# A change to a kernel

A Trainium2 kernel in raw Bass. Each change is traced through the code before it is run; then its result is given, and at the end why.

## The inputs

From the reference program:

~~~python
kernel_name = 'mk_gnn_resnorm_d1_gnn_r8_930787'
_drawn_inputs = setup_inputs
def setup_inputs(seed: int=0):
    np.random.seed(seed)
    _w = jnp.asarray
    def _rec_inputs():
        import jax
        import jax.numpy as jnp
        _gk = jax.random.key(seed)
        x = -0.0003713 + 1 * jax.random.normal(jax.random.fold_in(_gk, 1), (6250, 128), jnp.float32)
        _s = jax.random.randint(jax.random.fold_in(_gk, 2), (100000,), 0, 6250, jnp.int32)
        _d = jax.random.randint(jax.random.fold_in(_gk, 3), (100000,), 0, 6250, jnp.int32)
        _loop = jnp.arange(6250, dtype=jnp.int32)
        src = jnp.concatenate([_s, _d, _loop])
        dst = jnp.concatenate([_d, _s, _loop])
        _o = jnp.argsort(dst, stable=True)
        src = src[_o]
        dst = dst[_o]
        edge_attr_128 = 0.000189758 + 1.00013 * jax.random.normal(jax.random.fold_in(_gk, 11), (206250, 128), jnp.float32)
        return (x, src, dst, edge_attr_128)
    x, src, dst, edge_attr_128 = _rec_inputs()
    def _L0_gnn_setup():
        import jax, jax.numpy as jnp
        import numpy as np
        EPS = 1e-05
        key = jax.random.key(seed)
        ks = jax.random.split(key, 10)
        N, E, D = (12500, 50000, 128)
        H = 2 * D
        x = jax.random.normal(ks[0], (N, D), dtype=jnp.float32)
        edge_index = jax.random.randint(ks[1], (2, E), 0, N, dtype=jnp.int64)
        edge_attr = jax.random.normal(ks[2], (E, D), dtype=jnp.float32)
        s = 1.0 / np.sqrt(D)
        W1 = jax.random.uniform(ks[3], (D, H), jnp.float32, -s, s)
        b1 = jnp.zeros((H,), jnp.float32)
        W2 = jax.random.uniform(ks[4], (H, D), jnp.float32, -1.0 / np.sqrt(H), 1.0 / np.sqrt(H))
        b2 = jnp.zeros((D,), jnp.float32)
        ln_w = jnp.ones((D,), jnp.float32)
        ln_b = jnp.zeros((D,), jnp.float32)
        gn_w = jnp.ones((D,), jnp.float32)
        gn_b = jnp.zeros((D,), jnp.float32)
        gn_ms = jnp.ones((D,), jnp.float32)
        return {'x': x, 'edge_index': edge_index, 'edge_attr': edge_attr, 'W1': W1, 'b1': b1, 'W2': W2, 'b2': b2, 'ln_w': ln_w, 'ln_b': ln_b, 'gn_w': gn_w, 'gn_b': gn_b, 'gn_ms': gn_ms}
    _L0_gnn_all = _L0_gnn_setup()
    _L0_gnn_in = {k: v for k, v in _L0_gnn_all.items() if k in ('W1', 'b1', 'W2', 'b2', 'ln_w', 'ln_b', 'gn_w', 'gn_b', 'gn_ms')}
    del _L0_gnn_all
    return {'x': x, 'src': src, 'dst': dst, 'edge_attr_128': edge_attr_128, 'L0_gnn_W1': _L0_gnn_in['W1'], 'L0_gnn_b1': _L0_gnn_in['b1'], 'L0_gnn_W2': _L0_gnn_in['W2'], 'L0_gnn_b2': _L0_gnn_in['b2'], 'L0_gnn_ln_w': _L0_gnn_in['ln_w'], 'L0_gnn_ln_b': _L0_gnn_in['ln_b'], 'L0_gnn_gn_w': _L0_gnn_in['gn_w'], 'L0_gnn_gn_b': _L0_gnn_in['gn_b'], 'L0_gnn_gn_ms': _L0_gnn_in['gn_ms']}
def setup_inputs(seed=0):
    import zlib
    import numpy as np
    out = dict(_drawn_inputs(seed))
    spreads = {'L0_gnn_b1': (0.0, 0.8),
     'L0_gnn_b2': (0.0, 0.8),
     'L0_gnn_ln_w': (1.0, 0.6),
     'L0_gnn_ln_b': (0.0, 0.8),
     'L0_gnn_gn_w': (1.0, 0.2),
     'L0_gnn_gn_b': (0.0, 0.1),
     'L0_gnn_gn_ms': (1.0, 0.2)}
    factors = {}
    for name, (base, spread) in spreads.items():
        noise = np.random.default_rng([zlib.crc32(name.encode()), seed]).standard_normal(out[name].shape)
        drawn = base * np.exp(spread * noise) if base else spread * noise
        out[name] = jnp.asarray(drawn.astype(out[name].dtype))
    for name, factor in factors.items():
        out[name] = (out[name] * factor).astype(out[name].dtype)
    return out
~~~

## The kernel

This version passes the check below. Parts that the changes do not touch are left out, as marked.

~~~python
from contextlib import ExitStack
import concourse.bass as bass
from concourse import mybir
ALU = mybir.AluOpType
ACT = mybir.ActivationFunctionType
F32 = mybir.dt.float32
F32R = mybir.dt.float32r
BF16 = mybir.dt.bfloat16
I32 = mybir.dt.int32
I16 = mybir.dt.int16
AX_X = mybir.AxisListType.X
P = 128
EPS = 1e-5
SUBS = 4
PER = 6
SUB = P * PER
GROUP = SUBS * SUB
WINDOW = P // SUBS
SPREAD = P
HALF = SUBS * PER // 2
HALVES = 4
PLACES = 4
GPC = 2
HPC = 2 * GPC
# ... lines 25 to 27 left out
G_WINDOW = 72
G_HALF = G_TILES // 2
PAIR = 2
STRIDE = 16
CHUNK = 250
PAIRS = CHUNK // PAIR
BATCH = 25
BATCHES = PAIRS // BATCH
BP = BATCH + 1
INTER = 2
BLOCKS_B = BP // INTER
MARKED = 3
BANK = 5
BANKS = PAIRS // BANK
BPB = BATCH // BANK
CREDIT = BPB + 1
RING = 3
# ... lines 45 to 51 stand in the diff
SEARCH = 13
PIECE = 7
OPS = 4
ACT_TILES = 2
BLOCK = 4
def gnn_kernel(nc, x, src, dst, edge_attr, W1, b1, W2, b2, ln_w, ln_b, gn_w, gn_b, gn_ms, out):
    N, D = x.shape
    E = src.shape[0]
    H = W1.shape[1]
    HC = H // P
    FULL = E // GROUP
    REST = E - FULL * GROUP
    REST_P = REST // PER
    GROUPS = FULL + 1
    G_FULL = E // G_GROUP
    G_REST_P, G_REST_E = (E - G_FULL * G_GROUP) // G_TILES, (E - G_FULL * G_GROUP) % G_TILES
    G_GROUPS = G_FULL + 1
# ... lines 69 to 74 stand in the diff
    assert CHUNKS * CHUNK == N and CHUNKS % 2 == 1 and LEAD > LEAD0 + 3
    PASSES = -(-N // G_WINDOW)
    NT = -(-N // P)
    LAST = N - (NT - 1) * P
    BLOCKS = (NT - 1) // BLOCK
    assert PIECE * (LEAD - 1) == NT
    assert BLOCKS * BLOCK == NT - 1 and BLOCKS % 2 == 0
    KEYS = PAIR * NT
    SPAN = 2 * P
    ET = E // SPAN
    SETS = -(-ET // P)
    NPAIR = N // PAIR
    ROWS = E // STRIDE + 1
    LISTED = (ROWS - 1) * STRIDE + P
    assert N <= 1 << DST_SHIFT and 0 < LISTED - E <= P and LISTED % STRIDE == 0 and (ET * SPAN + P) // STRIDE < ROWS and STRIDE == 1 << 4
    listed = nc.dram_tensor("listed", (LISTED,), I32, kind="Internal").ap()
    listed_rows = bass.AP(listed.tensor, 0, [[STRIDE, LISTED // STRIDE], [1, STRIDE]])
    with ExitStack() as ctx:
        def sb(name, shape, dt=F32):
            return ctx.enter_context(nc.sbuf_tensor(name, shape, dt))
# ... lines 95 to 105 left out
        pool_m = sb("pool_m", [P, max(2 * NT * D, MARKED * (LW + KW))], BF16)
        mark_lo = [pool_m[:, s * (LW + KW):s * (LW + KW) + LW].rearrange("p (b v r) -> p b v r", v=P, r=INTER)
                   for s in range(MARKED)]
        mark_key = [pool_m[:, s * (LW + KW) + LW:(s + 1) * (LW + KW)].rearrange("p (b v r) -> p b v r", v=KEYS, r=INTER)
                    for s in range(MARKED)]
        x_raw = pool_m[:, 0:2 * NT * D].bitcast(F32)
        xs = x_raw.rearrange("p (t d) -> p t d", d=D)
        behind = pool_m[:, 2 * NT * D:MARKED * (LW + KW)]
        below = behind[:, 0:BELOW * SEARCH * PAIRS].rearrange("p (s v) -> p s v", s=BELOW)
# ... lines 115 to 118 left out
        stats = behind_f[:, 10 * NT:10 * NT + 6 * CHUNKS].rearrange("p (c s) -> p c s", s=6)
# ... lines 120 to 124 left out
        rows_i = agg[:, 0:GROUP].bitcast(I32)
        rows_f = agg[:, 0:GROUP]
        src_rows = agg[:, GROUP:2 * GROUP].bitcast(I32)
        dst_cols = sb("dst_cols", [P, GROUPS, SUBS * PER], BF16)
        first_of = sb("first_of", [P, SUBS])
        first_gap = sb("first_gap", [P, SUBS])
        place_row = sb("place_row", [P, GROUPS])
        place = sb("place", [P, 2, SPREAD])
        slot_i = sb("slot_i", [P, 1], I32)
# ... lines 134 to 139 left out
        gelu = behind_f[:, 10 * NT + 6 * CHUNKS:10 * NT + 6 * CHUNKS + 2 * BLOCK * P].rearrange("p (u n) -> p u n", u=2)
        w1 = sb("w1", [P, H])
        w2 = sb("w2", [P, HC, D])
        b1c = sb("b1c", [P, HC])
        par = sb("par", [P, 6])
        B2, LNW, LNB, GNW, GNB, GNM = range(6)
        COVER = 14
# ... lines 147 to 160 stand in the diff
        begins = sb("begins", [P, SPAN], I32)
        near = begins[:, 0:P]
        first_wide = begins[:, P:2 * P].bitcast(F32).rearrange("p (s w) -> p s w", s=SUBS)
        iota_i = begins[:, 0:P]
        junk = sb("junk", [P, SPAN])
        lo_i = sb("lo_i", [P, P], I32)
        hi_i = sb("hi_i", [P, P], I32)
        node_i = junk[:, P:2 * P].bitcast(I32)
        no_edges = lo_i[0:1, :]
        lo_f = sb("lo_f", [P, P])
        node_f = sb("node_f", [P, P])
        covered = sb("covered", [P, CHUNKS + 1])
        turned_lo = sb("turned_lo", [P, BATCHES, BP], BF16)
        turned_key = sb("turned_key", [P, BATCHES, BP], BF16)
        ident = sb("ident", [P, P])
        ones = sb("ones", [P, P])
        ones_b = sb("ones_b", [P, 1], BF16)
        base_i = sb("base_i", [1, P], I32)
        wide = sb("wide", [P, 2])
        flag_i = sb("flag_i", [1, 1], I32)
# ... lines 181 to 186 left out
        banks = [psum(f"bank{i}", [P, 512]) for i in range(8)]
        cps = banks[0:RING]
        eps = [b[:, 0:D] for b in banks[3:5]]
        turned_sum = [b[:, D:D + SPREAD] for b in banks[3:5]]
        turn_ps, sps = banks[6], banks[7]
        KEY0, LO0 = 0, P
        zps = [banks[u][:, :].rearrange("p (k n) -> p k n", k=HC) for u in range(2)]
        hps = [banks[2], banks[3]]
        ops = [banks[4], sps, banks[0], banks[1]]
# ... lines 196 to 204 left out
        x_high = sem("x_high")
        x_split = sem("x_split")
        consts_ready = sem("consts_ready")
        setup = sem("setup")
# ... lines 209 to 211 left out
        agg_zeroed = sem("agg_zeroed")
# ... lines 213 to 223 left out
        tile_staged = sem("tile_staged")
        row_staged = sem("row_staged")
        gathers_begun = sem("gathers_begun")
        begins_loaded = sem("begins_loaded")
# ... lines 228 to 230 left out
        keys_turned = sem("keys_turned")
# ... lines 232 to 299 left out
        def _(sp):
            sp.wait_ge(rows_padded, 2)
            sp.dma_start(rows_i[0:EVEN, :], dst_full[0:EVEN, :]).then_inc(dst_loaded, 16)
            sp.dma_start(rows_i[EVEN:FULL, :], dst_full[EVEN:FULL, :]).then_inc(dst_loaded, 16)
            sp.dma_start(rows_i[FULL:GROUPS, 0:REST], dst_rest).then_inc(dst_loaded, 16)
# ... lines 305 to 313 left out
            sp.wait_ge(halves_free, 2 * FULL + 2)
# ... lines 315 to 329 left out
            with sp.If(sp.value_load(flag_i[0:1, 0:1], min_val=0, max_val=1) > 0):
                with sp.Fori(0, PASSES) as w:
                    with sp.Fori(0, G_FULL) as g:
# ... lines 333 to 345 left out
            with sp.Fori(0, BLOCKS // 2) as k:
                sp.wait_ge(out_ready, 2 * (BLOCK - ACT_TILES) * (k + 1))
                sp.wait_ge(act_out_ready, 2 * ACT_TILES * (k + 1))
                sp.dma_start(out_blocks[k, :, :, :], xs[:, bass.ds(k * (2 * BLOCK), 2 * BLOCK), :]
                             ).then_inc(out_stored, 16)
            sp.wait_ge(out_ready, NT - ACT_TILES * BLOCKS)
            sp.dma_start(out[(NT - 1) * P:N, :], xs[0:LAST, NT - 1, :]).then_inc(out_stored, 16)
            sp.wait_ge(out_stored, 16 * (BLOCKS // 2 + 1))
        @block.gpsimd
# ... lines 355 to 361 stand in the diff
            for at, to in ((0, half), (half, NPAIR + 7)):
                pool.iota(pair_row[:, at:to], [[1, to - at]], base=at, channel_multiplier=0,
                          allow_small_or_imprecise_dtypes=True).then_inc(pair_row_ready, 1)
            for s, places in ((halves_free, HALVES), (sums_copied, 3), (sums_turned, 3), (edges_added, 2),
                              (banks_done, CREDIT), (chunk_summed, 1), (chunk_added, 1)):
                pool.sem_inc(s, places)
            pool.wait_ge(turned, TURNS)
            pool.wait_ge(listed_stored, 64)
            pool.memset(agg[:, :], 0.0).then_inc(agg_zeroed, 1)
# ... lines 371 to 384 stand in the diff
                                        bass.IndirectOffsetOnAxis(row_slot[0:PAIRS, 0:1], 0)
                                        ).then_inc(near_loaded, 16)
            pool.wait_ge(mode_ready, 1)
            with pool.If(pool.value_load(flag_i[0:1, 0:1], min_val=0, max_val=1) > 0):
                with pool.Fori(0, PASSES * G_GROUPS) as n:
                    pool.wait_ge(group_loaded, (n + 1) * 128)
                    pool.sem_inc(gathers_begun, 1)
                    for j in range(G_TILES):
                        pool.indirect_dma_start(g_edges[:, 2 + j // G_HALF, (j % G_HALF) * D:(j % G_HALF + 1) * D], None, x,
                                                bass.IndirectOffsetOnAxis(edge_src[:, j:j + 1], 0)
                                                ).then_inc(group_gathered, 16)
        @block.scalar
        def _(act):
            act.wait_ge(rows_padded, 1)
            whole = (SETS - 1) * P
            with nc.allow_non_contiguous_dma("a word of each tile"):
                act.dma_start(tile_end_i[:, 0:SETS - 1],
                              dst_tiles[0:whole, SPAN - 1].rearrange("(s p) -> p s", p=P)).then_inc(ends_loaded, 16)
                act.dma_start(tile_end_i[0:ET - whole, SETS - 1:SETS],
                              dst_tiles[whole:ET, SPAN - 1:SPAN]).then_inc(ends_loaded, 16)
            act.wait_ge(rows_padded, 2)
            act.dma_start(src_rows[0:EVEN, :], src_full[0:EVEN, :]).then_inc(src_loaded, 16)
            act.dma_start(src_rows[EVEN:FULL, :], src_full[EVEN:FULL, :]).then_inc(src_loaded, 16)
            act.dma_start(src_rows[FULL:GROUPS, 0:REST], src_rest).then_inc(src_loaded, 16)
# ... lines 409 to 415 left out
            listed_full = listed[0:FULL * GROUP].rearrange("(g e) -> g e", e=GROUP)
            act.dma_start(listed_full[0:EVEN, :], src_rows[0:EVEN, :]).then_inc(listed_stored, 16)
            act.dma_start(listed_full[EVEN:FULL, :], src_rows[EVEN:FULL, :]).then_inc(listed_stored, 16)
            act.dma_start(listed[FULL * GROUP:E].rearrange("(a e) -> a e", a=1), src_rows[FULL:GROUPS, 0:REST]
# ... lines 420 to 427 left out
            nc.scalar.copy(x_hi[:, :, :], x_raw.rearrange("p (t d) -> p t d", d=D)).then_inc(x_high, 1)
# ... lines 429 to 432 left out
            def round_copies(r):
                for j in range(GPC):
                    copy_sums(r * GPC + j, j)
            def copy_keys(c):
                act.wait_ge(marks_ready, c * BATCHES)
                act.wait_ge(keys_turned, c + 1)
                for at, to in ((LO0, turned_lo), (KEY0, turned_key)):
                    nc.scalar.copy(to[:, :, 0:BATCH], turn_ps[:, at:at + PAIRS].rearrange("p (b n) -> p b n", n=BATCH)
# ... lines 441 to 454 stand in the diff
                for k in range(BANKS):
                    act.wait_ge(banks_done, c * BANKS + (k + 1 + CREDIT))
                    nodes = BANK * PAIR
                    nc.scalar.copy(counts[:, :, k * nodes:(k + 1) * nodes].rearrange("p q (i m) -> p q i m", m=PAIR),
                                   cps[k % RING][:, 0:nodes * NT].rearrange("p (i q m) -> p q i m", q=NT, m=PAIR)
                                   ).then_inc(banks_free, 1)
# ... lines 461 to 468 stand in the diff
            copy_sums(FULL, 1)
            act.wait_ge(mode_ready, 1)
            with act.If(act.value_load(flag_i[0:1, 0:1], min_val=0, max_val=1) > 0):
                with act.Fori(0, PASSES * G_GROUPS) as n:
# ... lines 473 to 480 left out
            with act.Fori(0, CHUNKS // 2) as it:
                for u in range(2):
                    relu(u, it * 2 + (u + 1))
            relu(0, CHUNKS)
# ... lines 485 to 488 left out
            def activate(k, u, free, width):
                if free is not None:
                    act.wait_ge(out_turned, free)
                nc.scalar.activation(gelu[:, u, 0:width], h[:, bass.ds(k * (BLOCK * P), width)],
# ... lines 493 to 496 left out
            with act.Fori(1, BLOCKS // 2) as it:
# ... lines 498 to 503 left out
            with act.Fori(0, BLOCKS // OPS) as k:
                for u in range(OPS):
                    for t in range(ACT_TILES):
                        at = bass.ds(k * (OPS * BLOCK) + (u * BLOCK + t), 1)
# ... lines 508 to 511 left out
        def _(pe):
            def search(steps):
                for i in steps:
                    pe.wait_ge(below_ready, i + 1)
                    for c in range(i % 2 * SEARCH, min(CHUNKS, (i % 2 + 1) * SEARCH)):
                        at = (c - i % 2 * SEARCH) * PAIRS
                        last = nc.tensor.matmul(turn_ps[0:PAIRS, c:c + 1], below[:, i % BELOW, at:at + PAIRS],
                                                ones_b[:, :], start=(c == 0 and i == 0), stop=(i // 2 == SETS - 1),
                                                skip_group_check=True)
                    last.then_inc(below_used, 1)
# ... lines 522 to 524 left out
            nc.tensor.matmul(sps[:, 0:GROUPS], first_wide[0:GROUPS, :, :].rearrange("g s w -> g (s w)"),
                             ident[0:GROUPS, 0:GROUPS], start=True, stop=True, skip_group_check=True)
            nc.tensor.matmul(sps[0:1, P:P + GROUPS], first_of[0:GROUPS, 0:1], ident[0:GROUPS, 0:GROUPS],
                             start=False, stop=True, skip_group_check=True).then_inc(base_summed, 1)
            rows = rows_f.rearrange("g (s p e) -> g s p e", s=SUBS, e=PER)
            for t in range(SUBS * PER):
                k, s, j = t // HALF, t % HALF // (PER // 2), t % (PER // 2)
                last = nc.tensor.transpose(banks[t // PER][:, t % PER * GROUPS:(t % PER + 1) * GROUPS],
                                           rows[0:GROUPS, s, :, k * (PER // 2) + j], ident[0:GROUPS, 0:GROUPS])
                if t % PER == PER - 1:
                    last.then_inc(turned, 1)
            search(range(DST_AT + 1, 2 * SETS))
            def sum_half(u, s, k, subs=SUBS):
                oh = onehot[:, u % PLACES, :].rearrange("p (j w) -> p j w", w=WINDOW)
                for j in range(PER // 2):
                    for b in range(subs):
                        t = b * (PER // 2) + j
                        last = nc.tensor.matmul(eps[s][b * WINDOW:(b + 1) * WINDOW, :], oh[:, t, :],
                                                edges[:, u, t * D:(t + 1) * D], start=(k == 0 and j == 0),
                                                stop=(k == 1 and j == PER // 2 - 1), skip_group_check=True)
                last.then_inc(halves_free, 1)
# ... lines 546 to 555 left out
            def round_groups(r, first=False):
                for j in range(GPC):
                    for k in range(2):
                        u = 2 * j + k
                        begin_half(r * GPC + j, k, edge_loaded[u], r * 16 + 16)
                        sum_half(u, j, k)
                        if k == 0 and not (first and j == 0):
# ... lines 563 to 569 stand in the diff
                for at, rows in ((LO0, lo_f), (KEY0, node_f)):
# ... lines 571 to 577 stand in the diff
                    b = k // BPB
                    if k % BPB == 0:
                        pe.wait_ge(marks_ready, c * BATCHES + (b + 1))
                    if k >= RING:
                        pe.wait_ge(banks_free, c * BANKS + (k + 1 - RING))
                    for i in range(BANK):
                        n = (k % BPB) * BANK + i
                        last = nc.tensor.matmul(cps[k % RING][:, i * KEYS:(i + 1) * KEYS],
                                                mark_lo[b % MARKED][:, n // INTER, :, n % INTER],
                                                mark_key[b % MARKED][:, n // INTER, :, n % INTER],
                                                start=(i == 0), stop=(i == BANK - 1),
                                                skip_group_check=True)
                    last.then_inc(banks_done, 1)
                    if k in BURSTS:
                        u = BURSTS.index(k)
                        g = c * GPC + (LEAD * GPC + u // 2)
                        begin_half(g, u % 2, edge_loaded[u], (c + LEAD) * 16 + 16)
                        sum_half(u, u // 2, u % 2)
                        if u % 2 == 0:
                            turn_sums(g - 1, (u // 2 - 1) % GPC)
                    if k == KEYS_AT:
# ... lines 599 to 602 left out
                for q in range(NT):
                    for part in (x_hi, x_lo):
                        last = nc.tensor.matmul(sps[:, 0:CHUNK], part[:, q, :], counts[:, q, :],
                                                start=(q == 0 and part is x_hi), stop=(q == NT - 1 and part is x_lo))
                last.then_inc(chunk_summed, 1)
            pe.wait_ge(x_split, NT // PIECE)
            with pe.Fori(0, CHUNKS) as c:
                count_chunk(c)
            pe.wait_ge(cover_in, 1)
            pe.wait_ge(keys_ready, 2 * (CHUNKS + 1))
            nc.tensor.matmul(turn_ps[:, 0:TURNS + 2], ones[:, :], st[:, COVER:COVER + TURNS + 2], start=True, stop=True
                             ).then_inc(cover_summed, 1)
            for k in range(2):
                begin_half(FULL - 1, k, edge_loaded[k], (LEAD + CHUNKS) * 16 + 16)
# ... lines 617 to 626 left out
            with pe.If(pe.value_load(flag_i[0:1, 0:1], min_val=0, max_val=1) > 0):
                with pe.Fori(0, PASSES * G_GROUPS) as n:
                    pe.wait_ge(group_marked, n + 1)
                    pe.wait_ge(group_gathered, (n + 1) * (16 * G_TILES))
                    for i in range(4):
                        oh = g_onehot[:, i % 2, :].rearrange("p (j w) -> p j w", w=G_WINDOW)
                        for j in range(G_HALF):
                            last = nc.tensor.matmul(eps[0][0:G_WINDOW, :], oh[:, j, :], g_edges[:, i, j * D:(j + 1) * D],
                                                    start=(i == 0 and j == 0), stop=(i == 3 and j == G_HALF - 1))
                    last.then_inc(group_summed, 1)
# ... lines 637 to 641 left out
            def up(c, u, free):
                if free is not None:
                    pe.wait_ge(hidden_ready, free)
                for k in range(HC):
                    last = nc.tensor.matmul(zps[u][:, k, 0:CHUNK], w1[:, k * P:(k + 1) * P],
                                            agg[:, bass.ds(c * CHUNK, CHUNK)], start=True, stop=True,
                                            skip_group_check=True)
                last.then_inc(z_ready, 1)
            def down(u, count, free):
# ... lines 651 to 653 left out
                for k in range(HC):
                    last = nc.tensor.matmul(hps[u][:, 0:CHUNK], w2[:, k, :], hidden[:, u, k, :],
                                            start=(k == 0), stop=(k == HC - 1))
                last.then_inc(h_summed, 1)
# ... lines 658 to 671 left out
            def turn(u, count, free):
# ... lines 673 to 675 left out
                for t in range(BLOCK):
                    last = nc.tensor.transpose(ops[u][:, t * P:(t + 1) * P], gelu[:, u % 2, t * P:(t + 1) * P],
                                               ident[:, :])
                last.then_inc(out_turned, 1)
# ... lines 680 to 688 left out
        def _(dve):
            steps = [0]
            def link(ins, chain, count):
                count[0] += 1
                ins.then_inc(chain, 1)
                dve.wait_ge(chain, count[0])
# ... lines 695 to 706 left out
            link(dve.tensor_scalar(slot_i[:, :], prow_i[:, :], WINDOW - 1, None, ALU.bitwise_and), setup, steps)
            dve.tensor_copy(slot_f[:, :], slot_i[:, :])
            dve.tensor_scalar(pair_w[:, :], pair_f[:, :], float(1 << DST_SHIFT), None, ALU.mult)
# ... lines 710 to 712 left out
            link(dve.tensor_scalar(tile_end[:, :], tile_end_i[:, :], 1.0 / PAIR, None, ALU.mult), setup, steps)
            def search(i):
# ... lines 715 to 718 left out
                v = range(i % 2 * SEARCH * PAIRS, min(NPAIR, (i % 2 + 1) * SEARCH * PAIRS))
# ... lines 720 to 725 left out
            link(dve.scalar_tensor_tensor(src_rows[0:GROUPS, :], rows_i[0:GROUPS, :], DST_SHIFT, src_rows[0:GROUPS, :],
                                          ALU.logical_shift_left, ALU.bitwise_or), setup, steps)
            dve.engine_nop().then_inc(listed_ready, 1)
            link(dve.tensor_copy(rows_f[0:GROUPS, :], rows_i[0:GROUPS, :]), setup, steps)
            search(DST_AT)
            link(dve.tensor_reduce(first_of[0:GROUPS, :], rows_f[0:GROUPS, :].rearrange("g (s e) -> g s e", s=SUBS),
                                   AX_X, ALU.min), setup, steps)
            link(dve.tensor_scalar(first_gap[0:GROUPS, :], first_of[0:GROUPS, :], first_of[0:GROUPS, 0:1], None,
                                   ALU.subtract), setup, steps)
            for s in range(SUBS):
                part = rows_f[0:GROUPS, s * SUB:(s + 1) * SUB]
                dve.tensor_scalar(part, part, first_of[0:GROUPS, s:s + 1], None, ALU.subtract).then_inc(setup, 1)
            steps[0] += SUBS
            link(dve.tensor_copy(first_wide[0:GROUPS, :, :], first_gap[0:GROUPS, :].rearrange("g (s a) -> g s a", a=1)
                                 .to_broadcast([GROUPS, SUBS, WINDOW])), setup, steps)
            dve.engine_nop().then_inc(rows_ready, 1)
            for i in range(DST_AT + 1, DST_AT + 5):
                search(i)
            dve.wait_ge(base_summed, 1)
            dve.tensor_copy(base_i[:, 0:GROUPS], sps[0:1, P:P + GROUPS])
# ... lines 746 to 753 stand in the diff
            g_window = iota_f[:, 0:G_WINDOW].rearrange("p (a w) -> p a w", a=1).to_broadcast([P, G_HALF, G_WINDOW])
            def mark(g, k, j):
                dve.wait_ge(halves_free, g * 2 + (k + HALVES + 1 - PLACES))
                oh = onehot[:, (2 * j + k) % PLACES, :].rearrange("p (j w) -> p j w", w=WINDOW)
                of = dst_cols[:, bass.ds(g, 1), k * HALF:(k + 1) * HALF].rearrange("p a (t b) -> p (a t) b", b=1)
                dve.tensor_tensor(oh, window, of.to_broadcast([P, HALF, WINDOW]),
                                  ALU.is_equal).then_inc(onehot_ready, 1)
            def put(g, s):
                dve.wait_ge(sums_turned, g + 2)
                dve.tensor_scalar(place[:, s, :], iota_f[:, 0:SPREAD], place_row[:, bass.ds(g, 1)], None, ALU.is_equal
                                  ).then_inc(place_ready, 1)
            def base_of(g):
                return dve.value_load(base_i[0:1, bass.ds(g, 1)], min_val=0, max_val=N - 1)
            def add(g, s, base, chunks=None):
                dve.wait_ge(sums_turned, g + 4)
                dve.wait_ge(edges_added, g + 2)
                if chunks is not None:
                    dve.wait_ge(chunk_added, chunks)
                at = agg[:, bass.ds(base, SPREAD)]
                dve.tensor_tensor(at, at, turned_sum[s], ALU.add).then_inc(edges_added, 1)
            def round_groups(r, first=False, batches=0):
                for j in range(GPC):
                    mark(r * GPC + j, 0, j)
                    if not first:
                        add(r * GPC + (j - GPC), j, base_of(r * GPC + (j - GPC)))
                    mark(r * GPC + j, 1, j)
                    put(r * GPC + j, j)
                    if j < batches:
                        mark_batch(0, j)
            def split_x(i):
                at = bass.ds(i * PIECE, PIECE)
                dve.tensor_tensor(x_lo[:, at, :], xs[:, at, :], x_hi[:, at, :].bitcast(F32), ALU.subtract
                                  ).then_inc(x_split, 1)
            for i in range(DST_AT + 5, 2 * SETS):
                search(i)
                if i == DST_AT + 6:
                    dve.memset(tile_f[:, :], 0.0)
                    dve.memset(turned_lo[:, :, :], -1.0)
                    link(dve.memset(turned_key[:, :, :], -1.0), setup, steps)
                    dve.engine_nop().then_inc(pads_ready, 1)
# ... lines 794 to 815 stand in the diff
                prep_chain(dve.scalar_tensor_tensor(first_i[0:PAIRS, :], tile_f[0:PAIRS, bass.ds(c, 1)], float(SPAN),
# ... lines 817 to 824 stand in the diff
                dve.tensor_scalar(hi_i[0:PAIRS, :], w, SHIFT, (1 << DST_SHIFT - SHIFT) - 1, ALU.arith_shift_right,
                                  ALU.bitwise_and).then_inc(prep, 1)
                prep_chain(dve.tensor_scalar(node_i[0:PAIRS, :], w, DST_SHIFT, None, ALU.arith_shift_right), n + 3)
                prep_chain(dve.tensor_scalar(node_f[0:PAIRS, :], node_i[0:PAIRS, :], pair_f[0:PAIRS, bass.ds(c, 1)], None,
                                             ALU.subtract), n + 4)
                dve.scalar_tensor_tensor(junk[0:PAIRS, 0:P], node_f[0:PAIRS, :], -1.0, node_f[0:PAIRS, :],
                                         ALU.add, ALU.mult).then_inc(prep, 1)
                dve.tensor_copy(lo_f[0:PAIRS, :], lo_i[0:PAIRS, :]).then_inc(prep, 1)
                prep_chain(dve.scalar_tensor_tensor(node_f[0:PAIRS, :], hi_i[0:PAIRS, :], float(PAIR), node_f[0:PAIRS, :],
                                                    ALU.mult, ALU.add), n + 7)
                prep_chain(dve.scalar_tensor_tensor(node_f[0:PAIRS, :], junk[0:PAIRS, 0:P], float(KEYS), node_f[0:PAIRS, :],
                                                    ALU.mult, ALU.add), n + 8)
                dve.tensor_scalar(junk[0:PAIRS, 0:P], junk[0:PAIRS, 0:P], 0.0, 0.0, ALU.is_equal, ALU.add,
                                  accum_out=covered[0:PAIRS, bass.ds(c, 1)]).then_inc(keys_made, 1)
                dve.wait_ge(keys_made, c + 1)
            def mark_batch(c, b):
                if b == 0:
                    dve.wait_ge(keys_ready, c * 2 + 2)
                if b < BATCHES - MARKED:
                    dve.wait_ge(banks_done, c * BANKS + ((b + MARKED + 1) * BPB - BANKS + CREDIT))
                elif b >= MARKED:
                    dve.wait_ge(banks_done, c * BANKS + ((b - MARKED + 1) * BPB + CREDIT))
                for rows, to, n in ((turned_lo, mark_lo, P), (turned_key, mark_key, KEYS)):
                    of = rows[:, b:b + 1, :].rearrange("p a (b r) -> p (a b) r", r=INTER).rearrange(
                        "p b (a r) -> p b a r", a=1)
                    last = dve.tensor_tensor(to[b % MARKED], values[:, :, 0:n, :].to_broadcast([P, BLOCKS_B, n, INTER]),
# ... lines 851 to 905 stand in the diff
            dve.memset(st[:, 21:22], EPS)
            step(dve.memset(st[:, COVER:COVER + TURNS + 2], 0.0))
            dve.tensor_reduce(st[0:PAIRS, COVER:COVER + 1], covered[0:PAIRS, :], AX_X, ALU.add)
            dve.tensor_scalar(first_wide[0:GROUPS, :, 0], first_gap[0:GROUPS, :], float(SPREAD - WINDOW), None, ALU.is_gt)
            step(dve.tensor_scalar(first_wide[0:GROUPS, :, 1], first_gap[0:GROUPS, :], float(PAD // 2), None, ALU.is_lt))
            step(dve.tensor_tensor(first_wide[0:GROUPS, :, 0], first_wide[0:GROUPS, :, 0], first_wide[0:GROUPS, :, 1],
                                   ALU.mult))
            step(dve.scalar_tensor_tensor(first_wide[0:GROUPS, :, 0], first_gap[0:GROUPS, :], 0.0,
                                          first_wide[0:GROUPS, :, 0], ALU.is_lt, ALU.add))
            dve.tensor_reduce(st[0:GROUPS, COVER + 1:COVER + 2], first_wide[0:GROUPS, :, 0], AX_X, ALU.add)
            marked = GROUPS * SUBS * PER // TURNS
            every = dst_cols[:, :, :].rearrange("p g t -> p (g t)")
            for q in range(TURNS):
                step(dve.tensor_scalar(junk[:, :].bitcast(BF16)[:, 0:marked], every[:, q * marked:(q + 1) * marked],
# ... lines 920 to 930 stand in the diff
            step(dve.tensor_scalar(wide[:, 0:1], wide[:, 0:1], float(E + (SUBS - 1) * SUB), None,
                                   ALU.not_equal))
            step(dve.tensor_tensor(wide[:, 0:1], wide[:, 0:1], wide[:, 1:2], ALU.max))
# ... lines 934 to 938 left out
            add_chunk(CHUNKS - 1, FULL - 1)
            dve.wait_ge(chunk_added, CHUNKS + 1)
            for g in range(FULL - 1, GROUPS):
                add(g, g % GPC, base_of(g))
            dve.wait_ge(edges_added, GROUPS + 2)
            with dve.If(flag > 0):
                dve.memset(agg[:, :], 0.0).then_inc(agg_clear, 1)
                dve.memset(pass_base[:, :], -float(G_WINDOW)).then_inc(agg_clear, 1)
                dve.wait_ge(agg_clear, 2)
                with dve.Fori(0, PASSES) as w:
                    dve.tensor_scalar(pass_base[:, :], pass_base[:, :], float(G_WINDOW), None, ALU.add
# ... lines 950 to 952 left out
                    with dve.Fori(0, G_GROUPS) as g:
# ... lines 954 to 960 left out
                        for k in range(2):
                            oh = g_onehot[:, k, :].rearrange("p (j w) -> p j w", w=G_WINDOW)
                            near_k = edge_dst_f[:, k * G_HALF:(k + 1) * G_HALF].rearrange("p (j a) -> p j a", a=1)
                            last = dve.tensor_tensor(oh, g_window, near_k.to_broadcast([P, G_HALF, G_WINDOW]), ALU.is_equal)
                        last.then_inc(group_marked, 1)
                        dve.wait_ge(group_turned, n + 1)
                        at = agg[:, bass.ds(w * G_WINDOW, G_WINDOW)]
                        dve.tensor_tensor(at, at, turned_sum[0][:, 0:G_WINDOW], ALU.add).then_inc(group_added, 1)
# ... lines 969 to 971 left out
            def keep(c, u, count):
                hc = h[:, bass.ds(c * CHUNK, CHUNK)]
                dve.wait_ge(h_summed, count)
                dve.tensor_scalar(hc, hps[u][:, 0:CHUNK], par[:, B2:B2 + 1], None, ALU.add).then_inc(h_ready, 1)
                dve.wait_ge(h_ready, count)
                dve.bn_stats(stats[:, bass.ds(c, 1), :].rearrange("p a s -> p (a s)"), hc).then_inc(h_stats, 1)
# ... lines 978 to 981 left out
            dve.wait_ge(h_stats, CHUNKS)
# ... lines 983 to 986 left out
            dve.tensor_scalar(c(0), m, 1.0 / D, None, ALU.mult).then_inc(mean_in, 1)
# ... lines 988 to 991 left out
            dve.tensor_scalar(c(1), c(3), 1.0 / D, None, ALU.mult).then_inc(mean_in, 1)
# ... lines 993 to 1000 left out
            dve.scalar_tensor_tensor(c(9), v, c(9), c(8), ALU.mult, ALU.add).then_inc(root_in, 1)
# ... lines 1002 to 1011 left out
            def finish(t0, u, count, tiles, rows):
# ... lines 1013 to 1015 left out
                dve.scalar_tensor_tensor(y, y, 2.0, got, ALU.mult, ALU.add).then_inc(y_ready, 1)
# ... lines 1017 to 1033 left out
            steps = [1]
# ... lines 1035 to 1044 left out
            dve.tensor_tensor(rstd[:, :], rstd[:, :], lngap[:, :], ALU.add).then_inc(root_in, 1)
            dve.wait_ge(root_out, 3)
            lnstep(dve.reciprocal(rstd[:, :], rstd[:, :]))
            def normalise(t, rows):
                yt = xs[0:rows, bass.ds(t, 1), :].rearrange("p a d -> p (a d)")
                dve.tensor_scalar(yt, yt, lnmean[0:rows, bass.ds(t, 1)], rstd[0:rows, bass.ds(t, 1)],
                                  ALU.subtract, ALU.mult).then_inc(out_ready, 1)
# ... lines 1052 to 1079 left out
~~~

## The check

Each version is built for the chip and then run in the instruction-level simulator with its race detector on. The run must end, and the outputs must be finite and agree with the reference within bounds. A version can fail by a data race, a semaphore race, a deadlock, NaN or inf, wrong values, a read of memory that it has not written, or a refusal by the build. The simulator fills memory that was never written with NaN and refuses most reads of bytes that still belong to an earlier tile.

## Change 1, to the kernel above

~~~diff
--- before.py
+++ after.py
@@ -45,7 +45,8 @@
 SHIFT = 7
 DST_SHIFT = 13
 NO_EDGE = (1 << 30) - 1
-KEYS_AT = 20
+KEYS_AT = 5
+AHEAD = 3
 BURSTS = (2, 8, 14, 20)
 SUMS_AT = (11, 23)
 BELOW = 3
@@ -69,6 +70,7 @@
     CHUNKS = N // CHUNK
     LEAD = (FULL // GPC) - CHUNKS
     LEAD0 = 2
+    KEYS_ROUND = LEAD - 3
     EVEN = GROUPS // 32 * 32
     assert D == P and 0 < REST < SUB and REST_P * PER == REST and GROUPS <= 96 and FULL == (LEAD + CHUNKS) * GPC + 1
     assert G_REST_E > G_HALF and EVEN < FULL
@@ -147,14 +149,14 @@
         iota_f = sb("iota_f", [P, P])
         prow_i = sb("prow_i", [P, 1], I32)
         prow_f = sb("prow_f", [P, 1])
-        pair_i = sb("pair_i", [P, CHUNKS + 1], I32)
-        pair_f = sb("pair_f", [P, CHUNKS + 1])
-        pair_w = sb("pair_w", [P, CHUNKS + 1])
+        pair_i = sb("pair_i", [P, CHUNKS + 2], I32)
+        pair_f = sb("pair_f", [P, CHUNKS + 2])
+        pair_w = sb("pair_w", [P, CHUNKS + 2])
         tile_end_i = sb("tile_end_i", [P, SETS], I32)
         tile_end = sb("tile_end", [P, SETS])
-        tile_f = sb("tile_f", [P, CHUNKS + 1])
-        tile_rows = sb("tile_rows", [P, CHUNKS + 1, 2], I32)
-        tile_slot = sb("tile_slot", [P, 2], I32)
+        tile_f = sb("tile_f", [P, CHUNKS + 2])
+        tile_rows = sb("tile_rows", [P, CHUNKS + 2], I32)
+        tile_slot = sb("tile_slot", [P, 1], I32)
         row_slot = sb("row_slot", [P, 1], I32)
         first_i = sb("first_i", [P, 1], I32)
         first_f = sb("first_f", [P, 1])
@@ -355,7 +357,7 @@
         def _(pool):
             pool.iota(iota_i[:, :], [[1, P]], base=0, channel_multiplier=0)
             pool.iota(prow_i[:, :], [[0, 1]], base=0, channel_multiplier=1)
-            pool.iota(pair_i[:, :], [[PAIR * PAIRS, CHUNKS + 1]], base=0, channel_multiplier=PAIR)
+            pool.iota(pair_i[:, :], [[PAIR * PAIRS, CHUNKS + 2]], base=0, channel_multiplier=PAIR)
             pool.memset(ones_b[:, :], 1.0)
             pool.memset(ones[:, :], 1.0).then_inc(consts_ready, 1)
             half = SEARCH * PAIRS
@@ -371,14 +373,13 @@
             pool.wait_ge(below_ready, 2 * SETS)
             pool.iota(listing[:, 0:P * INTER], [[1, P], [0, INTER]], base=0, channel_multiplier=0,
                       allow_small_or_imprecise_dtypes=True).then_inc(pads_ready, 1)
-            with pool.Fori(0, CHUNKS + 1) as c:
+            with pool.Fori(0, CHUNKS + 2) as c:
                 pool.wait_ge(listed_stored, 64)
                 pool.wait_ge(tile_staged, c + 1)
                 pool.sem_inc(gathers_begun, 1)
-                for k in range(2):
-                    pool.indirect_dma_start(begins[0:PAIRS, k * P:(k + 1) * P], None, listed_rows,
-                                            bass.IndirectOffsetOnAxis(tile_slot[0:PAIRS, k:k + 1], 0)
-                                            ).then_inc(begins_loaded, 16)
+                pool.indirect_dma_start(begins[0:PAIRS, :], None, listed_rows,
+                                        bass.IndirectOffsetOnAxis(tile_slot[0:PAIRS, 0:1], 0)
+                                        ).then_inc(begins_loaded, 16)
                 pool.wait_ge(row_staged, c + 1)
                 pool.sem_inc(gathers_begun, 1)
                 pool.indirect_dma_start(near[0:PAIRS, :], None, listed_rows,
@@ -441,14 +442,14 @@
                                    ).then_inc(keys_ready, 1)
             for g in range(LEAD0 * GPC):
                 copy_sums(g, g % GPC)
-            with act.Fori(LEAD0, LEAD - 2) as r:
+            with act.Fori(LEAD0, KEYS_ROUND) as r:
                 round_copies(r)
             act.wait_ge(pads_ready, 2)
             act.wait_ge(keys_turned, 1)
             for at, to in ((LO0, turned_lo), (KEY0, turned_key)):
                 nc.scalar.copy(to[:, :, 0:BATCH], turn_ps[:, at:at + PAIRS].rearrange("p (b n) -> p b n", n=BATCH)
                                ).then_inc(keys_ready, 1)
-            for r in range(LEAD - 2, LEAD):
+            for r in range(KEYS_ROUND, LEAD):
                 round_copies(r)
             def copy_chunk(c):
                 act.wait_ge(chunk_summed, c + 1)
@@ -461,8 +462,7 @@
                     if k in SUMS_AT:
                         j = SUMS_AT.index(k)
                         copy_sums(c * GPC + (LEAD * GPC + j), j)
-                    if k == KEYS_AT:
-                        copy_keys(c + 1)
+                copy_keys(c + 1)
             with act.Fori(0, CHUNKS) as c:
                 copy_chunk(c)
             copy_sums(FULL - 1, 0)
@@ -563,7 +563,7 @@
                             turn_sums(r * GPC + (j - 1), (j - 1) % GPC)
             for r in range(LEAD0):
                 round_groups(r, r == 0)
-            with pe.Fori(LEAD0, LEAD - 2) as r:
+            with pe.Fori(LEAD0, KEYS_ROUND) as r:
                 round_groups(r)
             def turn_keys(c):
                 pe.wait_ge(keys_made, c + 1)
@@ -571,7 +571,7 @@
                     last = nc.tensor.transpose(turn_ps[:, at:at + PAIRS], rows[0:PAIRS, :], ident[0:PAIRS, 0:PAIRS])
                 last.then_inc(keys_turned, 1)
             turn_keys(0)
-            for r in range(LEAD - 2, LEAD):
+            for r in range(KEYS_ROUND, LEAD):
                 round_groups(r)
             def count_chunk(c):
                 for k in range(BANKS):
@@ -746,8 +746,8 @@
             link(dve.tensor_scalar(place_row[:, :], sps[:, 0:GROUPS], slot_f[:, 0:1], None, ALU.add), setup, steps)
             for q in range(TURNS):
                 dve.wait_ge(turned, q + 1)
-                dve.tensor_copy(dst_cols[:, :, q * PER:(q + 1) * PER].rearrange("p g t -> p t g"),
-                                banks[q][:, 0:PER * GROUPS].rearrange("p (t g) -> p t g", g=GROUPS)).then_inc(setup, 1)
+                dve.tensor_copy(dst_cols[:, :, q * PER:(q + 1) * PER],
+                                banks[q][:, 0:PER * GROUPS].rearrange("p (t g) -> p g t", g=GROUPS)).then_inc(setup, 1)
             steps[0] += TURNS
             dve.wait_ge(setup, steps[0])
             window = iota_f[:, 0:WINDOW].rearrange("p (a w) -> p a w", a=1).to_broadcast([P, HALF, WINDOW])
@@ -794,22 +794,15 @@
             round_groups(0, True)
             dve.wait_ge(below_used, 2 * SETS)
             link(dve.tensor_copy(tile_f[0:PAIRS, 0:CHUNKS], turn_ps[0:PAIRS, 0:CHUNKS]), setup, steps)
-            for k in range(2):
-                link(dve.tensor_scalar(tile_rows[:, :, k], tile_f[:, :], float(SPAN // STRIDE),
-                                       float(k * P // STRIDE), ALU.mult, ALU.add), setup, steps)
-            dve.wait_ge(agg_zeroed, 1)
-            round_groups(1)
-            dve.wait_ge(x_high, 1)
-            split_x(0)
+            link(dve.tensor_scalar(tile_rows[:, :], tile_f[:, :], float(SPAN // STRIDE), None, ALU.mult), setup, steps)
             def prep_chain(ins, count):
                 ins.then_inc(prep, 1)
                 dve.wait_ge(prep, count)
             STEPS = 10
             def stage_tile(c):
-                dve.tensor_copy(tile_slot[0:PAIRS, :], tile_rows[0:PAIRS, bass.ds(c, 1), :].rearrange(
-                    "p a k -> p (a k)")).then_inc(tile_staged, 1)
+                dve.tensor_copy(tile_slot[0:PAIRS, :], tile_rows[0:PAIRS, bass.ds(c, 1)]).then_inc(tile_staged, 1)
             def stage_row(c):
-                dve.wait_ge(begins_loaded, c * 32 + 32)
+                dve.wait_ge(begins_loaded, c * 16 + 16)
                 n = c * STEPS
                 prep_chain(dve.tensor_scalar(junk[0:PAIRS, :], begins[0:PAIRS, :], pair_w[0:PAIRS, bass.ds(c, 1)], 0.0,
                                              ALU.is_lt, ALU.add, accum_out=first_f[0:PAIRS, :]), n + 1)
@@ -817,8 +810,10 @@
                                                     first_f[0:PAIRS, :], ALU.mult, ALU.add), n + 2)
                 dve.tensor_scalar(row_slot[0:PAIRS, :], first_i[0:PAIRS, :], 4, None, ALU.arith_shift_right
                                   ).then_inc(row_staged, 1)
-            def make_keys(c):
+            def make_keys(c, before=True):
                 dve.wait_ge(near_loaded, c * 16 + 16)
+                if before:
+                    dve.wait_ge(keys_turned, c)
                 n = c * STEPS + 2
                 w = near[0:PAIRS, :]
                 dve.tensor_scalar(lo_i[0:PAIRS, :], w, P - 1, None, ALU.bitwise_and).then_inc(prep, 1)
@@ -851,55 +846,70 @@
                                              of.to_broadcast([P, BLOCKS_B, n, INTER]), ALU.is_equal)
                 last.then_inc(marks_ready, 1)
             stage_tile(0)
-            with dve.Fori(2, LEAD - 3) as r:
-                round_groups(r)
-                split_x(r - 1)
+            dve.wait_ge(agg_zeroed, 1)
+            round_groups(1)
             stage_row(0)
-            round_groups(LEAD - 3)
-            split_x(LEAD - 4)
-            split_x(LEAD - 3)
-            make_keys(0)
-            round_groups(LEAD - 2)
-            split_x(LEAD - 2)
+            dve.wait_ge(x_high, 1)
+            split_x(0)
+            split_x(1)
+            round_groups(2)
+            make_keys(0, False)
+            stage_tile(1)
+            split_x(2)
+            split_x(3)
+            round_groups(3)
+            stage_row(1)
+            split_x(4)
+            split_x(5)
+            round_groups(4)
+            split_x(6)
+            round_groups(5)
+            make_keys(1)
+            stage_tile(2)
             dve.wait_ge(x_split, NT // PIECE)
             dve.wait_ge(pads_ready, 2)
-            round_groups(LEAD - 1, batches=2)
-            def head(c, chunks):
+            round_groups(6, batches=2)
+            stage_row(2)
+            round_groups(7)
+            mark_batch(0, 2)
+            def first_group(c, chunks=None):
                 g = c * GPC + LEAD * GPC
-                stage_tile(c + 1)
-                if chunks is not None:
-                    mark_batch(c, 0)
+                base = base_of(g - GPC)
                 mark(g, 0, 0)
-                base = base_of(g - GPC)
-                if chunks is not None:
-                    mark_batch(c, 1)
-                add(g - GPC, 0, base, chunks)
                 mark(g, 1, 0)
                 put(g, 0)
-                mark_batch(c, 2)
-            def rest(c, before, groups):
-                g = c * GPC + LEAD * GPC
-                base = base_of(g + (1 - GPC))
+                add(g - GPC, 0, base, chunks)
+            def second_group(c, before, groups):
+                g = c * GPC + (LEAD * GPC + 1)
+                base = base_of(g - GPC)
                 if before is not None:
                     add_chunk(before, groups)
-                stage_row(c + 1)
+                mark(g, 0, 1)
+                mark(g, 1, 1)
+                put(g, 1)
+                add(g - GPC, 1, base, c + 1)
+            def chunk(c, before, groups, last=False):
+                second_group(c, before, groups)
                 mark_batch(c, 3)
-                mark(g + 1, 0, 1)
-                add(g + (1 - GPC), 1, base, c + 1)
-                mark(g + 1, 1, 1)
-                put(g + 1, 1)
                 mark_batch(c, 4)
-                make_keys(c + 1)
+                if not last:
+                    make_keys(c + 2)
+                    stage_tile(c + 3)
+                first_group(c + 1, c + 1)
+                if not last:
+                    for b in range(MARKED):
+                        mark_batch(c + 1, b)
+                    stage_row(c + 3)
             def add_chunk(c, groups):
                 dve.wait_ge(chunk_summed, c + 2)
                 dve.wait_ge(edges_added, groups + 2)
                 at = agg[:, bass.ds(c * CHUNK, CHUNK)]
                 dve.tensor_tensor(at, at, sps[:, 0:CHUNK], ALU.add).then_inc(chunk_added, 1)
-            head(0, None)
-            rest(0, None, None)
-            with dve.Fori(1, CHUNKS) as c:
-                head(c, c)
-                rest(c, c - 1, c * GPC + (LEAD * GPC - 1))
+            first_group(0)
+            chunk(0, None, None)
+            with dve.Fori(1, CHUNKS - 1) as c:
+                chunk(c, c - 1, c * GPC + (LEAD * GPC - 1))
+            chunk(CHUNKS - 1, CHUNKS - 2, (CHUNKS - 1) * GPC + (LEAD * GPC - 1), last=True)
             steps = [0]
             def step(ins):
                 link(ins, norm, steps)
@@ -920,11 +930,10 @@
                                        float(WINDOW), 0.0, ALU.is_lt, ALU.add,
                                        accum_out=st[:, COVER + 2 + q:COVER + 3 + q]))
             dve.engine_nop().then_inc(cover_in, 1)
-            for g in (FULL - 1, FULL):
-                mark(g, 0, g % GPC)
-                add(g - GPC, g % GPC, base_of(g - GPC), CHUNKS)
-                mark(g, 1, g % GPC)
-                put(g, g % GPC)
+            mark(FULL, 0, FULL % GPC)
+            add(FULL - GPC, FULL % GPC, base_of(FULL - GPC), CHUNKS)
+            mark(FULL, 1, FULL % GPC)
+            put(FULL, FULL % GPC)
             dve.wait_ge(cover_summed, 1)
             step(dve.tensor_reduce(wide[:, 0:1], turn_ps[:, 2:2 + TURNS], AX_X, ALU.add))
             dve.tensor_scalar(wide[:, 1:2], turn_ps[:, 0:1], float(E), None, ALU.not_equal)
~~~

### Trace

1. Hunks in order.
   - Constants: `KEYS_AT` 20→5; `AHEAD` is defined but no printed line reads it; `KEYS_ROUND = LEAD - 3`.
   - Buffers: `pair_i/f/w`, `tile_f`, `tile_rows` get `CHUNKS + 2` columns; `tile_slot` shrinks to one.
   - Pool: the `pair_i` iota widens, the loop makes `CHUNKS + 2` trips, and one 256-wide gather goes to `begins` (`begins_loaded` 16 per trip).
   - ACT: `KEYS_ROUND` bounds; `copy_keys(c + 1)` moves after the bank loop.
   - PE: `KEYS_ROUND` bounds around `turn_keys(0)`.
   - DVE: the `dst_cols` copy is reordered, `tile_rows` simplified, `make_keys` gains a `keys_turned` wait, the lead is unrolled, and `chunk`/`first_group`/`second_group` replace `head`/`rest`.
   - Tail: group 66 moves into the last `chunk`.

2. Constants: N=6250, CHUNKS=25, PAIRS=125, FULL=67, GROUPS=68, LEAD=8, KEYS_ROUND=5, NT=49, SETS=7, ET=805, BATCHES=5, BANKS=25, CREDIT=6.

3. Gather bounds. The largest slot is 805·16=12880, element 206080; 256 elements end at 206336. LISTED is 12890·16+128=206368. In bounds, and the old second half ended at the same place. Columns 25 and 26 of `tile_f` are zero from `dve.memset(tile_f[:, :], 0.0)`, so those trips read from tile 0. For trip 26 all 256 values may compare below `pair_w`; `first_i` is then 256 and the row slot 16, in bounds. `pair_w` is written over `[:, :]`; the line filling `pair_f` is left out, so its width is not shown.

4. Do the 27 Pool trips match? `stage_tile` runs for 0, 1, 2 and then `c + 3` for c=0..23, reaching 26. `stage_row` runs for the same indices. That is 27 of each. `make_keys` runs for 0, 1 and `c + 2` up to 25: 26 calls, matching the 26 columns of `covered` and the `2 * (CHUNKS + 1)` that PE awaits. No `wait_ge` on `near_loaded` covers near gather 26. It writes `begins[:,0:128]`, while the tail's `first_wide` lies in columns 128 to 255. Begins gather 26, which does cover those columns, is awaited by `stage_row(26)`. No printed later access touches the near bytes.

5. Buffer reuse in staging. The order is tile(c), row(c), keys(c), tile(c+1). `tile_slot` is rewritten after `dve.wait_ge(begins_loaded, c * 16 + 16)`. `begins` is refilled only after `tile_staged` c+1, which follows all reads of `near` (prep waited at n+3). `row_slot` is rewritten after `near_loaded`. `prep` advances by 2 in row and 8 in keys, so c·10+1 through c·10+10 is exact. `stage_row(0)` now runs earlier; the gather is still behind `listed_stored` 64 and `tile_staged`, the latter issued after DVE passed `base_summed`, so the old `first_wide` contents have been read.

6. Can `make_keys(c)` overwrite `lo_f`/`node_f` under PE's transposes? `dve.wait_ge(keys_turned, c)` requires `turn_keys(c-1)`. For c=0 nothing came before. Can that wait hang? For c=1, PE reaches `turn_keys(0)` after rounds 2 to 4; DVE has made keys 0 and finished round 5. In chunk c, `make_keys(c + 2)` needs turn c+1 at PE's k=5. `mark_batch(c, 4)` has already waited for 10 banks of that chunk, so k=5 is past. PE's turn c+1 needs keys c+1, made in the previous DVE chunk (keys 1 in the lead). No cycle.

7. Are `turn_ps` and `turned_lo/key` safe? PE writes keys c+1 after waiting for chunk c's first marks. DVE issues those after `keys_ready` 2c+2, so ACT's read of keys c is over. ACT's `copy_keys(c + 1)` waits `marks_ready` 5(c+1) and `keys_turned` c+2. The rest of the body at `if k == KEYS_AT` is left out.

8. Moving `copy_keys` behind the loop: DVE's marks of c+1 wait for it, and ACT's loop needs all 25 banks of chunk c. DVE has issued marks 3 and 4 of chunk c before that. ACT's k=11 and k=23 sum copies need PE bursts at 8 and 20, whose onehots come from `first_group(c)` and `second_group(c)`, both earlier. No cycle.

9. Group counters. `first_group(c)` with g=2c+16: `put` and `add(g-2)` both need `sums_turned` g+2, meaning group g-2 turned, which PE does at chunk c-1, k=14 (round 7 for c=0). `second_group(c)` with g=2c+17 needs group g-2 turned, at chunk c, k=2. That burst needs half (2c+16,0), already marked. Marking half (g,1) needs four halves back, (g-2,1), already summed at PE's k=8 or 20 of the previous chunk or in round 7. Marks, puts and adds remain in increasing g, so PE's counts stay aligned.

10. Does marking both halves before `add` expose a PSUM bank? Previously `mark(g, 0, 0)` also preceded `add(g - GPC, ...)`, so PE could already have been released by the onehot count; whatever guards the bank lies in `begin_half`, whose lines are left out. The add still needs the earlier turn.

11. `add_chunk(c-1)` waits `edges_added` 2c+15+2. Before it, groups 0 through 2c+14 are added: 2c+15 adds plus initial 2. Exact. `chunk_added` then equals c+1, which `second_group(c)` and `first_group(c + 1, c + 1)` ask for. Middle trip c=12: 39 adds, wait 41. Last, c=24: 63 adds, wait 65.

12. Tail: `first_group(25, 25)` marks 66 and adds 64. Then 67 is marked and 65 added; the latter needs turn 65, which can run behind half (66,0), already marked. `add_chunk(24, 66)` awaits 68 = 66 adds + 2. Adds 66 and 67 reach 70.

13. Mark slots: batches 0 and 1 of c+1 wait for banks 20 and 25 of chunk c. Slots 0 and 1 last held batches 3 and 4 there. Slot 2 follows batch 2, already consumed. Batches 0 and 1 of chunk 0 are in round 6, after `x_split` 7, `pads_ready` 2, and a `keys_ready` ACT can supply after round 4. `mark_batch(0, 2)` follows round 7. `split_x` covers 0 through 6 once each.

14. `dst_cols` holds the same values with both sides permuted alike; a PSUM read at a stride is legal for VectorE. `tile_rows` is 16 times an integer, converted to I32 as before. `agg_zeroed` still precedes round 1, the first add into `agg`; `stage_tile(0)` touches no `agg` bytes.

15. `gathers_begun`: no printed line waits on it. Every staging moved earlier relative to the rounds and chunks, so lower-bound waits are met no later. SBUF growth is negligible. DVE has more unrolled `value_load` calls; whether register space is limited cannot be seen.

16. Weighing: no printed wait is short or unreachable. The riskiest new access is `make_keys` overwriting `lo_f`/`node_f` two chunks ahead, closed by `dve.wait_ge(keys_turned, c)`. Residual risk lies in the unawaited last gather and the unseen lines. The forecast is a pass.

Verdict before the run: it passes the check (chance of passing: 81 in 100).

### Result

The version passed the check. It also gave the right result on a Trainium2 chip.

## Why change 1 passed

A near version read memory that it had not written, or went out of bounds:

~~~text
RuntimeError: Attempt to read data for sbuf tensor covered (id: 45) accessed memory that's partially uninitialized
~~~

From that version to this one:

~~~diff
--- before.py
+++ after.py
@@ -172,5 +172,5 @@
         lo_f = sb("lo_f", [P, P])
         node_f = sb("node_f", [P, P])
-        covered = sb("covered", [P, CHUNKS + 2])
+        covered = sb("covered", [P, CHUNKS + 1])
         turned_lo = sb("turned_lo", [P, BATCHES, BP], BF16)
         turned_key = sb("turned_key", [P, BATCHES, BP], BF16)
~~~

The easiest place to break is the match between buffer widths and the new trip counts. The change grows `pair_i`, `pair_f`, `pair_w`, `tile_f` and `tile_rows` to `CHUNKS + 2`, because staging now runs 27 times (0, 1, 2, then `c + 3` up to 26). Key making does not grow: `make_keys` runs for 0, for 1, and as `make_keys(c + 2)` for c = 0 to 23, since the last chunk skips it. That writes columns 0 to 25, each through `accum_out=covered[0:PAIRS, bass.ds(c, 1)]`.

The passing line is `covered = sb("covered", [P, CHUNKS + 1])`, exactly 26 columns. The tail reads all of them with `dve.tensor_reduce(st[0:PAIRS, COVER:COVER + 1], covered[0:PAIRS, :], AX_X, ALU.add)`.

The near version differs only in `CHUNKS + 2` there. Column 26 then has no printed writer, yet the reduce still reads it. The message names `covered` as "partially uninitialized"; the reduce is likely the reader, being the printed whole-row read. The rule, that a version can fail by a read of memory that it has not written, comes from the check's statement and the message. The result also reports a right answer on a chip for the passing version.

The trace in hindsight. Step 4 decided it: 27 tile stagings, 27 row stagings and 26 key calls, "matching the 26 columns of `covered`". Recounted, the keys are 0, 1 and 2 to 25, so 26 holds. Step 16 ranked the overwrite of `lo_f` and `node_f` as riskiest instead; the near version shows the width of `covered` as one that breaks, which step 4 had already closed. The pass settles for the check that the unawaited last near gather in step 4 and the deadlock doubts in steps 6, 8 and 9 do no harm. Steps 7 and 10 left bodies unseen, and step 15 saw no waiter of `gathers_begun` and left register space open.

To carry over. When a pipeline is deepened so that staging runs further ahead than the stage behind it, count the trips of each stage separately. Size each per-trip buffer that is later read whole to its own writer's count, as with `covered` at 26 beside the 27-column staging buffers.
